# A change to a kernel

A Trainium2 kernel in raw Bass. Each change is traced through the code before it is run; then its result is given, and at the end why.

## The inputs

From the reference program:

~~~python
kernel_name = 'mk_gps_d1_gnn_r8_a1f707'
~~~

The reference program's inputs, by name, type and shape:

~~~text
x: float32 [1250, 512]
src: int32 [40000]
dst: int32 [40000]
edge_attr_20: float32 [40000, 20]
edge_attr_3: float32 [40000, 3]
edge_weight: float32 [40000]
L0_gnn_W_in2f_s: float32 [128, 128]
L0_gnn_W_in2f_v: float32 [128, 128]
L0_gnn_Wf1: float32 [20, 128]
L0_gnn_bf1: float32 [128]
L0_gnn_Wf2: float32 [128, 768]
L0_gnn_bf2: float32 [768]
L0_gnn_W1_s: float32 [256, 128]
L0_gnn_W1_v: float32 [256, 128]
L0_gnn_W2_s: float32 [128, 128]
L0_gnn_W2_v: float32 [128, 128]
L0_mix_Wq: float32 [512, 512]
L0_mix_bq: float32 [512]
L0_mix_Wk: float32 [512, 512]
L0_mix_bk: float32 [512]
L0_mix_Wv: float32 [512, 512]
L0_mix_bv: float32 [512]
L0_mix_Wo: float32 [512, 512]
L0_mix_bo: float32 [512]
L0_mix_gamma: float32 [512]
L0_mix_beta: float32 [512]
L0_ffn_router_w: float32 [8, 512]
L0_ffn_w_gate: float32 [8, 512, 1024]
L0_ffn_w_up: float32 [8, 512, 1024]
L0_ffn_w_down: float32 [8, 1024, 512]
~~~

## The kernel

This version passes the check below. Parts that the changes do not touch are left out, as marked.

~~~python
from contextlib import ExitStack
import concourse.bass as bass
from concourse import mybir
import numpy as np
F32 = mybir.dt.float32
BF16 = mybir.dt.bfloat16
I32 = mybir.dt.int32
U32 = mybir.dt.uint32
ALU = mybir.AluOpType
ACT = mybir.ActivationFunctionType
AX = mybir.AxisListType
P = 128
N, D = 1250, 512
NC_, CR = 10, 125
DJ = D // P
E = 40000
EP, EC = 125, 320
assert EP * EC == E
EF = E // P
# ... lines 20 to 25 left out
GC = FG * QC
NF = -(-NQ // FG)
W = 32
NG = -(-N // P)
TS = P // W
NB = NG * TS
assert N <= W * NB
DIV_S = 16
DIV_M = -(-2 ** DIV_S // NB)
assert N * DIV_M < 2 ** 24 and all((n * DIV_M) >> DIV_S == n // NB for n in range(N))
# ... lines 36 to 43 left out
SCOLS = -(-SMAX // P)
# ... lines 45 to 52 left out
ZI = len(RUNS)
assert all((NB + (q == RUNS[0][1])) * (w // q - 1) + (q == RUNS[0][1]) <= P for w, q in RUNS)
H = 8
EX, HID = 8, 1024
HM = HID // P
BLK = 128
HALF = BLK // 2
NBLK = 2 * N // BLK + 3 * EX + 2
LOG2 = float(np.log(2.0))
Y0 = float(1.0 / np.sqrt(4.0 * np.pi))
Y1 = float(np.sqrt(3.0 / (4.0 * np.pi)))
# ... lines 64 to 69 left out
C_ID, C_TRI, C_IOTA = 0, P, 2 * P
C_REV = C_IOTA + NB
C_ONE = C_REV + EX
C_TILE = C_ONE + P
C_RANK = C_TILE + SCOLS
NKEEP = C_RANK + P
C_TRI2 = NKEEP
C_PICK = C_TRI2 + P
C_REACH = C_PICK + ZI * NB
C_INV = C_REACH + ZI
C_OWN = C_INV + ZI
C_MASK = C_OWN + ZI
# ... lines 82 to 88 stand in the diff
    c[:, C_TRI:C_TRI + P] = np.triu(np.ones((P, P)), 1)
    c[:, C_IOTA:C_IOTA + NB] = np.arange(NB)
    c[:, C_REV:C_REV + EX] = EX - np.arange(EX)
# ... lines 92 to 98 stand in the diff
    pick = c[:, C_PICK:C_REACH].reshape(P, ZI, NB)
    for d, (w, q) in enumerate(RUNS):
        m = w // q - 1
        b, k = p // m, p % m
        used = b < NB
        pick[p[used], d, b[used]] = 1.0
        c[:, C_REACH + d] = np.where(used, (k + 1) * q, 1)
        c[:, C_OWN + d] = np.where(used, -(k + 1), 0)
        c[:, C_INV + d] = 1.0 / q
        c[:, C_MASK + d] = np.full(P, w - 1, np.int32).view(np.float32)
# ... lines 109 to 117 left out
        self.eng, self.sem, self.n = eng, sem, 0
# ... lines 119 to 125 left out
def gps_layer(nc, t, out):
    ctx = ExitStack()
    with ctx:
        def sb(name, shape, dt=F32):
            return ctx.enter_context(nc.sbuf_tensor(name, shape, dt))
        def sem(name):
            return ctx.enter_context(nc.semaphore(name))
# ... lines 133 to 139 stand in the diff
        const = sb("const", [P, NKEEP])
        ident = const[:, C_ID:C_ID + P]
        xrow = sb("xrow", [P, NC_, D])
        stats = sb("stats", [P, NC_, 6])
        mv = sb("mv", [P, NC_, 2])
        rstd = sb("rstd", [P, NC_])
        small = sb("small", [P, 4])
        st_group = sb("st_group", [1, SCOLS * P // (NS // TS), 8], I32)
        scratch = sb("scratch", [P, TS * SCOLS * P])
        st_tile = scratch[0:1, :].bitcast(I32).rearrange("p (s j) -> p s j", j=TS)
        passes = sb("passes", [1, 1], I32)
        perm = sb("perm", [1, NB], I32)
        pair = sb("pair", [P, 2, NC_, 2])
        slot_f = sb("slot_f", [P, 2, NC_])
        slots = sb("slots", [P, 2, NC_], I32)
        tok_b = sb("tok_b", [P, NC_, 2], BF16)
        starts = sb("starts", [1, 2 * EX + 1], I32)
        bias = sb("bias", [P, D])
        wf2 = sb("wf2", [P, D])
# ... lines 159 to 174 left out
        def wait_alone(eng, s, value):
            eng.wait_ge(s, value)
            eng.sem_inc(passed, 1)
# ... lines 178 to 185 left out
        with ExitStack() as inner:
            def sbi(name, shape, dt=F32):
                return inner.enter_context(nc.sbuf_tensor(name, shape, dt))
            to_i = sbi("to_i", [P, EK], I32)
            sconst = sbi("sconst", [P, NCONST - NKEEP])
            at_i = sbi("at_i", [P, EK], I32)
            at_f = sbi("at_f", [P, EK])
            bk = sbi("bk", [P, EK], BF16)
            from_i = sbi("from_i", [P, EK], I32)
# ... lines 195 to 200 left out
            place = sbi("place", [P, EK], I32)
            tri_b, sel_b, col_b = sbi("tri_b", [P, P], BF16), sbi("sel_b", [P, NB], BF16), sbi("col_b", [P, P + NB - 1], BF16)
            cnt_i, nt, off, end = sbi("edges_i", [P, 1], I32), sbi("nt", [P, 1]), sbi("off", [P, 1]), sbi("end", [P, 1])
# ... lines 204 to 206 left out
            tail_i, rest_i, zero_at = sbi("tail_i", [P, ZI], I32), sbi("rest_i", [P, ZI], I32), sbi("zero_at", [P, ZI], I32)
            nrow = sbi("nrow", [P, 3, NB])
            key_row, key, rank = sbi("key_row", [P // 2, NB]), sbi("key", [P // 2, 1]), sbi("rank", [P // 2, 1])
            beats, order = sbi("beats", [P // 2, NB]), sbi("order", [P // 2, NB])
            sorted_ = sbi("sorted", [P // 2, 3, NB])
            ns, ends, first = sbi("ns", [P, NG]), sbi("ends", [P, NG]), sbi("first", [P, NG])
            past, inside = sbi("past", [P, SCOLS, NG]), sbi("inside", [P, SCOLS, NG])
            tile0, tile1 = sbi("tile0", [P, NG, TS]), sbi("tile1", [P, NG, TS])
            spread = sbi("spread", [P, TS, NG])
# ... lines 216 to 222 stand in the diff
            wf1 = sbi("wf1", [P, QC * P])
            fT = sbi("fT", [P, 2, FG, P])
            soft = sbi("soft", [P, 2, QC * P])
            eq = sbi("eq", [P, 2, QC, W])
            rec = sbi("rec", [P, 3, QC, RECW])
            ks = sbi("ks", [P, 2, D])
            x_space = sbi("x_space", [P, DJ * N + NC_ * D])
            xT = x_space[:, 0:DJ * N].rearrange("p (m n) -> p m n", m=DJ)
            xn = x_space[:, DJ * N:].rearrange("p (c d) -> p c d", c=NC_)
            wq, wk, wv, wo = (sbi(n, [P, DJ, D]) for n in ("wq", "wk", "wv", "wo"))
            rows = sbi("rows", [P, 5, D])
# ... lines 234 to 237 left out
            qT = spare[:, 0:DJ * N].rearrange("p (m n) -> p m n", m=DJ)
            ke = spare[:, DJ * N:DJ * N + 2 * D].rearrange("p (a d) -> p a d", a=2)
            kt_ = sbi("kt_", [P, 2, D])
# ... lines 241 to 261 left out
            var_ready, root_done, mean_s, pe_s = (sem(n_) for n_ in ("var_ready", "norm_root", "norm_done", "turned"))
            turned_copied, table_mm, table_copied, table_out = (
                sem("turned_copied"), sem("table_mm"), sem("table_copied"), [sem("table_out0"), sem("table_out1")])
            load_m, load_q, dump_made, zeros_out = sem("load_m"), sem("load_q"), sem("empty_slots"), sem("zero_rows_out")
# ... lines 266 to 297 left out
            def offsets(eng, g):
                if g == 0:
                    eng.wait_ge(tabs_done, 1)
                return {(g, j): v for j, v in enumerate(read_row(eng, perm[0:1, g * TS:(g + 1) * TS], 0, NB - 1))}
            assert PROJ_END <= NQ
            if True:
                @block.sync
                def _(sp):
                    flat = lambda n: t[n].rearrange("p t -> (p t)")
                    main = lambda n: flat(n)[0:P * EF].rearrange("(p t) -> p t", t=EF)
                    last = lambda n: flat(n)[P * EF:E].rearrange("(p t) -> p t", t=1)
# ... lines 309 to 311 left out
                    sp.dma_start(to_i[:ELAST, EF:EK], last("src")).then_inc(load_s, 16)
                    sp.dma_start(sconst[:], t["consts"][:, NKEEP:]).then_inc(load_c, 16)
                    sp.dma_start(const[:], t["consts"][:, 0:NKEEP]).then_inc(load_c, 16)
                    def edges(g):
                        c0, n_ = g * GC, min(GC, EF - g * GC)
                        sp.dma_start(raw[:, g % 2, 0:n_, :], rows_[0:P * EF, :].rearrange("(p t) r -> p t r", t=EF)[:, c0:c0 + n_, :]).then_inc(raw_in[g % 2], 16)
# ... lines 318 to 323 left out
                    for j in range(QC):
                        sp.dma_start(wf1[j * W:j * W + R, j * P:(j + 1) * P], t["L0_gnn_Wf1"]).then_inc(load_f, 16)
                        sp.dma_start(wf1[j * W + RONE:j * W + RONE + 1, j * P:(j + 1) * P], t["bf1"].rearrange("p o -> o p")).then_inc(load_f, 16)
                    sp.dma_start(from_i[:, 0:EF], main("dst")).then_inc(load_e, 16)
                    sp.dma_start(from_i[:ELAST, EF:EK], last("dst")).then_inc(load_e, 16)
# ... lines 329 to 333 left out
                    for u in range(NQ):
# ... lines 335 to 339 left out
                        if u == KEYS_IN:
# ... lines 341 to 343 left out
                            for i, n in enumerate(("bk", "bv", "bo", "gamma", "beta")):
                                sp.dma_start(rows[:, i, :], t[n].to_broadcast([P, D])).then_inc(load_m, 16)
                        if u == ZEROS_OUT:
                            sp.wait_ge(quad_mm, u)
                            sp.dma_start(z_rows[N:N + P, :], zeros[:, 0:D]).then_inc(zeros_out, 16)
                            sp.dma_start(acc[N:N + P, :], zeros[:, 0:D]).then_inc(zeros_out, 16)
                            sp.wait_ge(dump_made, 1)
                            sp.dma_start(slot_list.rearrange("(p b) o -> p (b o)", p=P), dump[:].rearrange("p b o -> p (b o)")).then_inc(zeros_out, 16)
                        if u == QUERIES_IN:
# ... lines 353 to 356 left out
                            sp.dma_start(bias[:], t["bf2"].to_broadcast([P, D])).then_inc(load_w, 16)
# ... lines 358 to 376 left out
                def _(pool):
# ... lines 378 to 392 left out
                    for d, (_, q) in enumerate(RUNS):
                        nc.gpsimd.indirect_dma_start(out=edge_list.rearrange("(g a) r -> g (a r)", a=q),
                                                     out_offset=bass.IndirectOffsetOnAxis(ap=zero_at[:, d:d + 1].bitcast(U32), axis=0),
                                                     in_=zeros[:, 0:q * RECW], in_offset=None, bounds_check=NT * P // q - 1, oob_is_err=False).then_inc(zeroed, 16)
                    for u in range(NQ):
# ... lines 398 to 402 left out
                        for j in range(min(QC, EK - u * QC)):
                            c = u * QC + j
                            n_ = P if c < EF else ELAST
                            nc.gpsimd.indirect_dma_start(
                                out=edge_list, out_offset=bass.IndirectOffsetOnAxis(ap=place[:n_, c:c + 1].bitcast(U32), axis=0),
                                in_=rec[:n_, u % 3, j, :], in_offset=None).then_inc(placed[u % 3], 16)
                @block.tensor
                def _(pe):
                    def quad(u):
# ... lines 412 to 418 left out
                        nc.tensor.matmul(HP[u % 2][:, 0:k_ * P // W], fT[:k_, g % 2, u % FG, :], wf1[:k_, 0:k_ * P // W], start=True, stop=True).then_inc(quad_mm, 1)
# ... lines 420 to 558 left out
                    nc.tensor.matmul(bank[MM][:, 320:321], sconst[:, C_TRI2 - NKEEP:C_TRI2 - NKEEP + P], nt[:], start=True, stop=True).then_inc(once_mm, 1)
# ... lines 560 to 623 left out
                def _(act):
# ... lines 625 to 629 left out
                    def copy_edges(g):
# ... lines 631 to 637 left out
                        nc.scalar.copy(fT[:, g % 2, 0:n_, :], TQ[:, 0:n_ * P].rearrange("p (i e) -> p i e", e=P)).then_inc(f_done, 1)
# ... lines 639 to 656 left out
                    def copy_table(c):
# ... lines 658 to 660 left out
                        nc.scalar.mul(tab[:CR, c % 2, :], bank[2][:CR, :], float(P) ** -0.5).then_inc(table_copied, 1)
# ... lines 662 to 679 left out
                    def copy_o(c):
# ... lines 681 to 685 left out
                        nc.scalar.copy(aoT[:, c % 2, :, :], bank[2][:, 0:DJ * CR].rearrange("p (j n) -> p j n", j=DJ)).then_inc(o_turned, 1)
# ... lines 687 to 691 left out
                    def copy_final(c):
# ... lines 693 to 695 left out
                        nc.scalar.copy(xc[:, c % 2], bank[2][:, 0:DJ * CR].rearrange("p (j n) -> p j n", j=DJ)).then_inc(x_cols, 1)
# ... lines 697 to 700 left out
                    nc.scalar.copy(sel_b[:], sconst[:, C_SEL - NKEEP:C_SEL - NKEEP + NB]).then_inc(cast_s, 1)
                    act.wait_ge(wf1_clear, 1)
                    for k in range(2):
                        z0, z1 = k * RUNS[0][1] * RECW // 2, (k + 1) * RUNS[0][1] * RECW // 2
                        nc.scalar.activation(zeros[:, z0:z1], half[:, 0:1].to_broadcast([P, z1 - z0]), ACT.Copy, scale=0.0).then_inc(zeros_made, 1)
# ... lines 706 to 738 left out
                def _(dve):
# ... lines 740 to 759 left out
                    def equal(u):
# ... lines 761 to 764 left out
                        nc.vector.tensor_tensor(eq[:, u % 2, 0:n_], iota.to_broadcast([P, n_, W]),
                                                at_f[:, u * QC:u * QC + n_].unsqueeze(2).to_broadcast([P, n_, W]), ALU.is_equal).then_inc(eq_done, 1)
                    def record_known(u):
# ... lines 768 to 775 left out
                        nc.vector.tensor_tensor(r[:, :, RO:RDST].rearrange("p j (v w) -> p j v w", v=4),
                                                eq[:, u % 2, 0:n_].unsqueeze(2).to_broadcast([P, n_, 4, W]),
                                                cc[:, u // FG % 2, u % FG * QC:u % FG * QC + n_, :].unsqueeze(3).to_broadcast([P, n_, 4, W]), ALU.mult).then_inc(hot_done, 1)
# ... lines 779 to 785 left out
                    def position(n_, b, c0, c1):
# ... lines 787 to 789 left out
                        nc.vector.copy_predicated(place_f[:, n_ % 2, c0:c1], member[:, b, c0:c1].bitcast(mybir.dt.uint16),
                                                  PB[n_ % RING][:, 0:c1 - c0]).then_inc(pos_read, 1)
                    def ranks():
                        h_ = P // 2
# ... lines 794 to 824 left out
                    def tables_b():
                        for j in range(SCOLS):
                            pick = inside[:, j, :].unsqueeze(1).to_broadcast([P, TS, NG])
# ... lines 828 to 869 left out
                    def normalise(c):
# ... lines 871 to 879 left out
                        for b in range(2):
                            o = bank[b][:CR, :].rearrange("p (g d) -> p g d", g=2)
                            for g in range(2):
                                h = 4 * b + 2 * g
                                ins = nc.vector.tensor_tensor(
                                    ao[:CR, c % 2, h * 64:(h + 2) * 64].rearrange("p (h d) -> p h d", h=2),
                                    o[:, g, 0:P].rearrange("p (h d) -> p h d", h=2),
                                    den[:CR, c % 2, h:h + 2].unsqueeze(2).to_broadcast([CR, 2, 64]), ALU.mult)
# ... lines 888 to 903 left out
                    def keep_folded(n_):
                        dve.wait_ge(once_mm, TABLES + 1 + n_)
                        if n_ == 0:
                            nc.vector.tensor_copy(kt_[:, 0, 0:3 * P], bank[4][:, 0:3 * P])
                            for w, m in ((routw, DJ), (rout_v, 3)):
                                ins = nc.vector.scalar_tensor_tensor(w[:], bank[5][:, 0:EX].unsqueeze(1).to_broadcast([P, m, EX]), -1.0 / D, w[:], ALU.mult, ALU.add)
# ... lines 910 to 924 left out
                    link(nc.vector.tensor_scalar(at_i[:], to_i[:], float(DIV_M), None, ALU.mult))
                    link(nc.vector.tensor_scalar(at_i[:], at_i[:], DIV_S, None, ALU.arith_shift_right))
                    link(nc.vector.scalar_tensor_tensor(bk[:], at_i[:], float(-NB), to_i[:], ALU.mult, ALU.add))
                    link(nc.vector.memset(bk[ELAST:, EF:EK], -1.0))
                    for b in range(NB):
                        nc.vector.tensor_scalar(member[:, b, :], bk[:], float(b), None, ALU.is_equal).then_inc(member_s, 1)
# ... lines 931 to 939 left out
                    link(nc.vector.tensor_scalar(cnt_i[:], cum[:, EK - 1:EK], float(P - 1), None, ALU.add))
# ... lines 941 to 944 left out
                    link(nc.vector.tensor_scalar(off[:], bank[MM][:, 320:321], float(P), float(P), ALU.mult, ALU.add))
                    nc.vector.tensor_tensor(end[:], off[:], cum[:, EK - 1:EK], ALU.add)
                    link(nc.vector.scalar_tensor_tensor(base_i[:], cum[:], off[:, 0:1], col, ALU.add, ALU.subtract))
                    for k, v in enumerate((nt, off, end)):
                        ins = nc.vector.tensor_scalar(diag[:, k, :], const[:P // 2, C_ID:C_ID + NB], v[:P // 2, 0:1], None, ALU.mult)
# ... lines 950 to 954 left out
                    er_ = bank[MM][:, 328 + 2 * NB:328 + 3 * NB].unsqueeze(1).to_broadcast([P, ZI, NB])
                    link(nc.vector.tensor_tensor(picked[:], sconst[:, C_PICK - NKEEP:C_PICK - NKEEP + ZI * NB].rearrange("p (d b) -> p d b", b=NB), er_, ALU.mult))
                    link(nc.vector.tensor_reduce(tail[:], picked[:], AX.X, ALU.add))
                    link(nc.vector.tensor_scalar(tail_i[:], tail[:], -1.0, None, ALU.mult))
                    link(nc.vector.tensor_tensor(rest_i[:], tail_i[:], sconst[:, C_MASK - NKEEP:C_MASK - NKEEP + ZI].bitcast(I32), ALU.bitwise_and))
                    nc.vector.tensor_tensor(no_run[:], rest_i[:], sconst[:, C_REACH - NKEEP:C_REACH - NKEEP + ZI], ALU.is_lt).then_inc(zero_idx, 1)
# ... lines 961 to 965 left out
                    for u in range(1, NQ + 1):
                        if u < NQ:
                            equal(u)
                        if u >= 2:
                            record_known(u - 1)
# ... lines 971 to 977 stand in the diff
                        if u % FG == 2 and u // FG + 1 < NF:
                            weights_b(u // FG + 1)
                        for b in POS_AT.get(u, ()):
                            position(NB + b, b, CC, EK)
                        if u - 1 in POS_AT and u not in POS_AT:
# ... lines 983 to 1009 left out
                        if u == TABS_AT - 1:
                            dve.wait_ge(once_mm, TABLES_A)
                            nc.vector.tensor_copy(st_tile[:, :, TS - 1], TAB[TS - 1][0:1, 0:SCOLS * P])
                            nc.vector.tensor_scalar(st_group[:, :, 0:NS // TS], TAB[TS][0:1, 0:SCOLS * P].rearrange("p (i u) -> p i u", u=NS // TS), float(NG - 1), None, ALU.min)
# ... lines 1014 to 1023 left out
                        if u == KV_END:
                            diagonal()
                            dve.wait_ge(load_w, 16 * (9 + len(ROUT_PARTS)))
                            a, b = float(2 * P) ** -0.5, float(P) ** -0.5
                            nc.vector.tensor_scalar(w1[:, 0, :], w1[:, 0, :], Y0 * a, None, ALU.mult)
                            nc.vector.tensor_scalar(w1[:, 1, :], w1[:, 1, :], a / float(np.sqrt(3.0)), None, ALU.mult)
# ... lines 1030 to 1051 left out
        halves = [w_ctx.enter_context(nc.sbuf_tensor(n_, [P, max(3 * DJ * HID, NG * 8 * P)], F32)) for n_ in ("shared0", "shared")]
        shared0, shared = halves
        wgate, wup, wdown = ([h_[:, i_ * DJ * HID:(i_ + 1) * DJ * HID].rearrange("p (j h) -> p j h", j=nj) for h_ in halves]
                             for i_, nj in enumerate((DJ, DJ, HM)))
        w_in_s = [sem(f"expert_loaded{u}") for u in range(2)]
        w_views = [(wgate, t["L0_ffn_w_gate"].rearrange("e (j p) h -> p (e j) h", p=P), DJ),
                   (wup, t["L0_ffn_w_up"].rearrange("e (j p) h -> p (e j) h", p=P), DJ),
                   (wdown, t["L0_ffn_w_down"].rearrange("e (m p) d -> p (e m) d", p=P), HM)]
        with ExitStack() as agg_ctx:
            agg = shared[:, 0:NG * 8 * P].rearrange("p (g c) -> p g c", g=NG)
            with ExitStack() as edge_ctx:
# ... lines 1063 to 1065 left out
                G = 8
# ... lines 1067 to 1079 left out
                if True:
                    @block.sync
                    def _(sp):
# ... lines 1083 to 1091 left out
                        def fetch(u, tiles):
                            for j in range(TS):
                                sp.dma_start(er[:, u, j, :], edge_list[bass.ds(tiles[j] * P, P), :]).then_inc(rec_in[u], 16)
# ... lines 1095 to 1105 left out
                    def _(pool):
                        n = n_passes(pool)
                        def gather(k):
                            ix = er[:, k // TS, k % TS, RDST:RDST + 1].bitcast(U32)
                            nc.gpsimd.indirect_dma_start(out=gat[:, k % G, :], out_offset=None, in_=table,
                                                         in_offset=bass.IndirectOffsetOnAxis(ap=ix, axis=0)).then_inc(gathered[k % G], 16)
# ... lines 1112 to 1126 left out
                    def _(act):
                        n = n_passes(act)
                        def copy_hidden(u, st):
                            act.wait_ge(turned_h, st + 1)
                            act.wait_ge(w_mm, st * TS + TS)
                            nc.scalar.copy(hT[:, u % 2, :], TP[u % 2][:]).then_inc(h_done, 1)
                        def seed(k, q):
                            if not (isinstance(q, int) and q < TS):
                                act.wait_ge(made, q * 2 - 2 * (TS - 1))
                            nc.scalar.copy(WP[k % TS][:], bias[:]).then_inc(seeded, 1)
                        def store_sums(st, b):
                            act.wait_ge(summed, st + 3)
                            act.wait_ge(sums_read, st + 1)
                            nc.scalar.copy(agg[:, bass.ds(b, 1), :].rearrange("p b c -> p (b c)"), SUMS).then_inc(sums_read, 1)
# ... lines 1141 to 1187 left out
                    def _(pe):
                        n = n_passes(pe)
                        def turn_hidden(u, st, landed):
                            pe.wait_ge(rec_in[u], landed)
                            for j in range(TS):
                                ins = nc.tensor.transpose(TP[u % 2][:, j * P:(j + 1) * P], er[:, u, j, 0:P], ident)
                            ins.then_inc(turned_h, 1)
# ... lines 1195 to 1298 left out
            with ExitStack() as node_ctx:
# ... lines 1300 to 1309 left out
                m1, m2, mx, dd, mneg = (sbn(n_, [P, NC_]) for n_ in ("m1", "m2", "mx", "dd", "mneg"))
# ... lines 1311 to 1337 left out
                if True:
# ... lines 1339 to 1350 left out
                    def _(pe):
# ... lines 1352 to 1378 left out
                        nc.tensor.matmul(bank[5][:, 0:NC_ * EX], const[:CR, C_ONE:C_ONE + P], by_e, start=True, stop=True).then_inc(p_mm2, 1)
                        nc.tensor.matmul(bank[7][:CR, 0:NC_ * EX], const[:CR, C_TRI:C_TRI + CR], by_e, start=True, stop=True).then_inc(p_mm2, 1)
# ... lines 1381 to 1421 left out
                    def _(dve):
# ... lines 1423 to 1431 left out
                        for k in range(2):
                            nc.vector.tensor_copy(pair[:CR, k, :, 0].bitcast(I32), tok[:CR, :])
# ... lines 1434 to 1458 left out
                        R_ = [CR, NC_, EX]
                        rev = const[:CR, C_REV:C_REV + EX].unsqueeze(1).to_broadcast(R_)
                        def first_max(lg_, m, k):
                            link(nc.vector.tensor_reduce(m[:CR, :], lg_, AX.X, ALU.max))
                            link(nc.vector.tensor_tensor(t1[:CR], lg_, m[:CR, :].unsqueeze(2).to_broadcast(R_), ALU.is_equal))
                            link(nc.vector.tensor_tensor(t2[:CR], t1[:CR], rev, ALU.mult))
                            link(nc.vector.tensor_reduce(mx[:CR, :], t2[:CR], AX.X, ALU.max))
                            link(nc.vector.tensor_tensor(oh[:CR, k], t2[:CR], mx[:CR, :].unsqueeze(2).to_broadcast(R_), ALU.is_equal))
                        lg = prod[:CR, 0]
                        link(nc.vector.tensor_tensor(lg, lsum[:CR], x_log[:CR], ALU.add))
                        first_max(lg, m1, 0)
# ... lines 1470 to 1472 left out
                        link(nc.vector.tensor_tensor(dd[:CR], m2[:CR], m1[:CR], ALU.subtract))
# ... lines 1474 to 1478 left out
                        link(nc.vector.tensor_scalar(cnt_i[:], cnt_f[:], 1.0, float(HALF - 1), ALU.max, ALU.add))
# ... lines 1480 to 1499 left out
                        each = lambda a: a.unsqueeze(1).to_broadcast(R_)
                        link(nc.vector.tensor_tensor(pos[:CR], pos[:CR], each(before[:CR, 0:NC_ * EX:NC_]), ALU.subtract))
                        nc.vector.scalar_tensor_tensor(pos_2[:CR], each(off_e[:CR, :]), float(BLK), pos[:CR], ALU.mult, ALU.add)
# ... lines 1503 to 1505 left out
                        link(nc.vector.scalar_tensor_tensor(pos[:CR], t2[:CR], float(HALF), pos_2[:CR], ALU.mult, ALU.add))
                        link(nc.vector.tensor_tensor(prod[:CR], oh[:CR], pos[:CR].unsqueeze(1).to_broadcast([CR, 2, NC_, EX]), ALU.mult))
                        link(nc.vector.tensor_reduce(slot_f[:CR], prod[:CR], AX.X, ALU.add))
                        nc.vector.tensor_copy(slots[:CR], slot_f[:CR])
                        dve.wait_ge(e_done, 1)
                        link(nc.vector.tensor_scalar(mx[:CR], dd[:CR], 1.0, None, ALU.add))
                        link(nc.vector.reciprocal(pair[:CR, 0, :, 1], mx[:CR]))
                        nc.vector.tensor_tensor(pair[:CR, 1, :, 1], dd[:CR], pair[:CR, 0, :, 1], ALU.mult).then_inc(routed, 1)
        with ExitStack() as inner:
            def sbi(name, shape, dt=F32):
# ... lines 1516 to 1524 stand in the diff
            zN = sbi("zN", [P, DJ, BLK])
            sg = sbi("sg", [P, 2, D])
            hid = sbi("hid", [P, 2, D])
# ... lines 1528 to 1544 stand in the diff
                    return eng.value_load(starts[0:1, LAST_RUN:LAST_RUN + 1], min_val=LAST_RUN, max_val=NBLK)
                @block.sync
                def _(sp):
                    sp.wait_ge(z_in, 32)
                    sp.wait_ge(x2_done, NC_)
                    for c in range(NC_):
# ... lines 1551 to 1553 left out
                    with sp.Fori(0, EX // 2 - 1) as e2:
                        for u in range(2):
                            end = sp.value_load(starts[0:1, bass.ds(e2 * 4 + (2 * u + 2), 1)], min_val=1, max_val=NBLK)
                            wait_alone(sp, y_mm, end)
                            for w, view, nj in w_views:
                                sp.dma_start(w[u][:, :, :], view[:, bass.ds((e2 * 2 + (u + 2)) * nj, nj), :]).then_inc(w_in_s[u], 16)
                    sp.wait_ge(last_in, 16)
                    flat = lambda a: a.rearrange("n d -> (n d)").rearrange("(a b) -> a b", a=80)
                    sp.dma_start(flat(out), flat(acc[0:N, :])).then_inc(stored, 16)
                    sp.wait_ge(stored, 16)
                @block.gpsimd
                def _(pool):
                    nb = n_blocks(pool)
                    pool.sem_inc(turned, 1)
                    def enter(n0, n1):
                        for n_ in range(n0, n1):
                            k, c = n_ // NC_, n_ % NC_
                            nc.gpsimd.indirect_dma_start(
                                out=slot_list, out_offset=bass.IndirectOffsetOnAxis(ap=slots[:CR, k, c:c + 1].bitcast(U32), axis=0),
                                in_=pair[:CR, k, c, :], in_offset=None).then_inc(y_out, 16)
                    def gather(ix):
                        nc.gpsimd.indirect_dma_start(out=zb[:], out_offset=None, in_=z_rows,
                                                     in_offset=bass.IndirectOffsetOnAxis(ap=ix.bitcast(U32), axis=0)).then_inc(z_in, 16)
                    def give(waited):
                        wait_alone(pool, gated, waited)
                        nc.gpsimd.indirect_dma_start(out=acc, out_offset=bass.IndirectOffsetOnAxis(ap=to[:, 0:1].bitcast(U32), axis=0),
                                                     in_=yo[:], in_offset=None, compute_op=ALU.add).then_inc(y_out, 16)
                    pool.wait_ge(routed, PAIRS)
                    enter(0, 2)
                    for u in range(ZB):
                        pool.wait_ge(z_out[u], 16 * len(range(u, NC_, ZB)))
                    pool.wait_ge(ids_found, 1)
                    gather(first_ids[:, 0:1])
                    enter(2, 6)
# ... lines 1588 to 1613 stand in the diff
                def _(pe):
                    def first_tokens(n_):
                        for c in range(NC_):
# ... lines 1617 to 1623 stand in the diff
                    first_tokens(1)
# ... lines 1625 to 1641 stand in the diff
                                                           start=(m == 0), stop=(m == HM - 1), skip_group_check=True)
# ... lines 1643 to 1660 stand in the diff
                    def beside(u):
                        return [(0, HALF, u), (HALF, BLK, 1 - u)]
                    pe.wait_ge(z_in, 16)
# ... lines 1664 to 1669 stand in the diff
                        for u in range(2):
                            run_blocks(at[2 * u], at[2 * u + 1], alone(u))
                            wait_alone(pe, w_in_s[1 - u], e2 * 48 + 48 * (u + 1))
                            run_blocks(at[2 * u + 1], at[2 * u + 2], beside(u))
                    at = read_row(pe, starts[0:1, LAST_RUN - 3:LAST_RUN + 1], 0, NBLK)
                    run_blocks(at[0], at[1], alone(0))
# ... lines 1676 to 1678 left out
                @block.scalar
                def _(act):
                    nb = n_blocks(act)
                    act.wait_ge(z_done, NC_)
                    nc.scalar.activation(rstd[:CR, :], rstd[:CR, :], ACT.Silu)
                    act.sem_inc(y_bank, 1)
# ... lines 1685 to 1694 stand in the diff
                        act.wait_ge(gated, b)
                        nc.scalar.copy(yraw[:], bank[4][:]).then_inc(y_bank, 1)
                        gated_rows(b)
                @block.vector
                def _(dve):
                    nb = n_blocks(dve)
                    def copy_turned(blocks):
                        dve.wait_ge(turned, blocks)
                        nc.vector.tensor_copy(zT[:], zN[:]).then_inc(zt_done, 1)
                    def turn(landed):
                        dve.wait_ge(z_in, landed)
                        for i in range(BLK // W):
                            for q in range(P // W):
                                ins = nc.vector.transpose(zN[q * W:(q + 1) * W, :, i * W:(i + 1) * W],
                                                          zb[i * W:(i + 1) * W, :].rearrange("t (j p) -> t j p", j=DJ)[:, :, q * W:(q + 1) * W])
                        ins.then_inc(turned, 1)
                    def picks(n_):
# ... lines 1712 to 1718 stand in the diff
                        link(nc.vector.tensor_tensor(rank_in[:CR, n_], near[:CR, 0], near[:CR, 1], ALU.add))
                    link = dve_chain.on(dve)
                    link(nc.vector.tensor_scalar(slot_f[:CR], slot_f[:CR], 1.0, None, ALU.add))
                    in_block(0)
                    picks(0)
                    link(nc.vector.tensor_scalar(slot_f[:CR], slot_f[:CR], -float(BLK), 0.0, ALU.add, ALU.max))
                    in_block(1)
                    def read_ids(n_):
                        dve.wait_ge(ids_mm, n_ + 1)
# ... lines 1728 to 1734 stand in the diff
                        dve.wait_ge(y_bank, b + 2)
                        dve.wait_ge(y_out, b * 16 + LISTED)
                        dve.wait_ge(to_in, b * 16 + 16)
                        nc.vector.tensor_scalar(yo[:], yraw[:], to[:, 1:2], None, ALU.mult).then_inc(gated, 1)
                    def block_(b, last):
# ... lines 1740 to 1767 stand in the diff
def kernel(**inputs):
    import concourse.bacc as bacc
    from concourse.bass_utils import run_bass_kernel_spmd
    a = {k: np.asarray(v) for k, v in inputs.items()}
    f32 = a["edge_weight"].dtype
    records = np.concatenate([a["edge_attr_20"], a["edge_weight"][:, None], np.zeros((E, 3), f32), a["edge_attr_3"],
                              np.zeros((E, REC - RY - 3), f32)], axis=1)
    four = lambda w: np.ascontiguousarray(np.stack([w[:, 0, :, 0], w[:, 1, :, 0], w[:, 1, :, 1], w[:, 0, :, 1]], axis=1).reshape(w.shape[0], D))
    host = {
        "consts": constants(), "x": a["x"], "records": records.reshape(EP, EC, REC),
        "src": a["src"].reshape(EP, EC), "dst": a["dst"].reshape(EP, EC),
        "token_cols": np.ascontiguousarray(np.arange(N, dtype=np.int32).reshape(NC_, CR).T),
        "bf1": a["L0_gnn_bf1"].reshape(P, 1), "bf2": four(a["L0_gnn_bf2"][:4 * P].reshape(1, 2, P, 2)),
        "wf2": four(a["L0_gnn_Wf2"][:, :4 * P].reshape(P, 2, P, 2)),
        "w1s": np.ascontiguousarray(a["L0_gnn_W1_s"].reshape(P, 2, P)), "w1v": np.ascontiguousarray(a["L0_gnn_W1_v"].reshape(P, 2, P)),
        "routw": np.ascontiguousarray(a["L0_ffn_router_w"].T.reshape(DJ, P, EX).transpose(1, 0, 2)),
        "wq": _by_component(a["L0_mix_Wq"]), "wk": _by_component(a["L0_mix_Wk"]), "wv": _by_component(a["L0_mix_Wv"]),
        "wo": np.ascontiguousarray(a["L0_mix_Wo"].reshape(DJ, P, D).transpose(1, 0, 2)),
        "bq": np.ascontiguousarray(a["L0_mix_bq"].reshape(DJ, P).T),
    }
    for n in ("bk", "bv", "bo", "gamma", "beta"):
        host[n] = a["L0_mix_" + n].reshape(1, D)
# ... lines 1790 to 1794 left out
    for n, v in host.items():
        v = np.ascontiguousarray(v)
        arrays[f"in_{n}"] = v
        aps[n] = nc.dram_tensor(f"in_{n}", v.shape, mybir.dt.from_np(v.dtype), kind="ExternalInput").ap()
    out = nc.dram_tensor("out_x", (N, D), F32, kind="ExternalOutput").ap()
# ... lines 1800 to 1802 left out
~~~

## The check

Each version is built for the chip and then run in the instruction-level simulator with its race detector on. The run must end, and the outputs must be finite and agree with the reference within bounds. A version can fail by a data race, a semaphore race, a deadlock, NaN or inf, wrong values, a read of memory that it has not written, or a refusal by the build. The simulator fills memory that was never written with NaN and refuses most reads of bytes that still belong to an earlier tile. The race detector takes semaphore waits and drains, with what follows from them, as order. Queue order serves between TensorE's matmuls and transposes, except in the row-tile case below; on another engine it does not order a compute instruction's write after an earlier compute instruction's read, whatever the distance. It also counts as data races, when nothing orders them, two engines on one PSUM bank and 32-partition quadrant, reads included; two matmuls from different row tiles of one tiling mode into one bank and quadrant; and two Pool instructions in which different Q7 cores both read or both write the same 16 partitions, the cores being counted from each operand's start partition. A wait on an engine's compute instruction covers its earlier compute instructions. Most reads of SBUF or PSUM bytes last written under another tensor's name are refused, padding included.

## Change 1, to the kernel above

~~~diff
--- before.py
+++ after.py
@@ -82,7 +82,7 @@
 C_SEL = C_MASK + ZI
 C_COL = C_SEL + NB
 C_DUMP = C_COL + P + NB - 1
-NCONST = C_DUMP + NBLK + 1
+NCONST = C_DUMP + NBLK + 3
 def constants():
     c = np.zeros((P, NCONST), np.float32)
     c[:, C_ID:C_ID + P] = np.eye(P)
@@ -92,7 +92,7 @@
     c[:, C_ONE:C_ONE + P] = 1.0
     c[:, C_TILE:C_RANK] = np.arange(P)[:, None] + P * np.arange(SCOLS)
     c[:, C_RANK:NKEEP] = 1 + np.arange(P)
-    c[:, C_DUMP:] = N + np.arange(P * (NBLK + 1)).reshape(P, NBLK + 1) % P
+    c[:, C_DUMP:] = N + np.arange(P * (NBLK + 3)).reshape(P, NBLK + 3) % P
     half = np.triu(np.ones((P // 2, P // 2)), 1)
     c[:P // 2, C_TRI2:C_TRI2 + P // 2] = c[P // 2:, C_TRI2 + P // 2:C_TRI2 + P] = half
     p = np.arange(P)
@@ -133,7 +133,7 @@
         table = nc.dram_tensor("node_table", (N, D), F32, kind="Internal").ap()
         edge_list = nc.dram_tensor("edge_list", (NT * P, RECW), F32, kind="Internal").ap()
         z_rows = nc.dram_tensor("z_rows", (N + P, D), F32, kind="Internal").ap()
-        slot_list = nc.dram_tensor("slot_list", ((NBLK + 1) * BLK, 2), F32, kind="Internal").ap()
+        slot_list = nc.dram_tensor("slot_list", ((NBLK + 3) * BLK, 2), F32, kind="Internal").ap()
         acc = nc.dram_tensor("out_sums", (N + P, D), F32, kind="Internal").ap()
         psum = ctx.enter_context(nc.psum_tensor("psum", [P, 8 * 512], F32))
         bank = [psum[:, i * 512:(i + 1) * 512] for i in range(8)]
@@ -216,7 +216,7 @@
             tb = sbi("tb", [P, TS + 1, SCOLS])
             t_lo, t_hi = sbi("t_lo", [P, SCOLS, TS]), sbi("t_hi", [P, SCOLS, TS])
             half = sbi("half", [P, 1])
-            dump = sbi("dump", [P, NBLK + 1, 2])
+            dump = sbi("dump", [P, NBLK + 3, 2])
             raw = sbi("raw", [P, 2, GC, REC])
             rsq, rn, rc = sbi("rsq", [P, GC, 3]), sbi("rn", [P, 2, GC]), sbi("rc", [P, GC])
             cc = sbi("cc", [P, 2, GC, TS])
@@ -971,7 +971,7 @@
                             record_hidden(u - 1)
                         if u == 1:
                             link(nc.vector.memset(dump[:], 0.0))
-                            nc.vector.tensor_copy(dump[:, :, 0].bitcast(I32), sconst[:, C_DUMP - NKEEP:C_DUMP - NKEEP + NBLK + 1]).then_inc(dump_made, 1)
+                            nc.vector.tensor_copy(dump[:, :, 0].bitcast(I32), sconst[:, C_DUMP - NKEEP:C_DUMP - NKEEP + NBLK + 3]).then_inc(dump_made, 1)
                             weights_a(1)
                         if u % FG == 0 and u // FG + 1 < NF:
                             weights_a(u // FG + 1)
@@ -1516,9 +1516,9 @@
                 return inner.enter_context(nc.sbuf_tensor(name, shape, dt))
             ids = sbi("ids", [P, 2])
             to = sbi("to", [P, 2])
-            first_ids = sbi("first_ids", [P, 2], I32)
+            first_ids = sbi("first_ids", [P, 3], I32)
             near = sbi("near", [P, 2, NC_])
-            rank_in = sbi("rank_in", [P, 2, NC_])
+            rank_in = sbi("rank_in", [P, 3, NC_])
             pick = sbi("pick", [P, 2, NC_, P], BF16)
             zb = sbi("zb", [P, D])
             zT = sbi("zT", [P, DJ, BLK])
@@ -1528,17 +1528,19 @@
             hidT = sbi("hidT", [P, HM, BLK])
             yo = sbi("yo", [P, D])
             yraw = sbi("yraw", [P, D])
-            sums_in, last_to = sbi("sums_in", [P, D]), sbi("last_to", [P, 2])
+            sums_in = sbi("sums_in", [P, D])
             last_in, last_out = sem("last_sums_loaded"), sem("last_rows_out")
-            ids_in, z_in, turned, zt_done, gu_mm, silu_done, hid_done, hid_turned, hid_copied, y_mm, y_bank, y_out = (sem(n_) for n_ in (
-                "ids_loaded", "tokens_gathered", "tokens_turned", "tokens_copied", "gate_up_mm", "silu_done", "hidden_done", "hidden_turned_b", "hidden_copied_b",
+            ids_in, z_in, turned, zt_done, gu_mm, silu_done, hid_done, hid_turned, y_mm, y_bank, y_out = (sem(n_) for n_ in (
+                "ids_loaded", "tokens_gathered", "tokens_turned", "tokens_copied", "gate_up_mm", "silu_done", "hidden_done", "hidden_turned_b",
                 "down_mm", "down_bank", "down_added"))
             LISTED = 16 * 2 * NC_
-            gated, hid_first, first_turned = sem("gated"), sem("hidden_first"), sem("hidden_first_turned")
+            gated = sem("gated")
             picked_s, ids_mm, ids_found, to_in, stored = (sem(n_) for n_ in (
                 "first_tokens_picked", "first_tokens_mm", "first_tokens_found", "targets_loaded", "stored"))
             if True:
-                GATE, UP, Y, TURNED = (bank[0], bank[2]), (bank[1], bank[3]), bank[4], (bank[7], bank[5])
+                GATE, UP, Y = (bank[0], bank[2]), (bank[1], bank[3]), bank[4]
+                PIECES = ([(0, D)], [(0, D // 2), (D // 2, D)])
+                READY = {0: 1, HM // 2: 2, HM // 2 + HM // 4: 3}
                 LAST_RUN = 2 * EX - 1
                 def n_blocks(eng):
                     eng.wait_ge(routed, STARTS)
@@ -1588,26 +1590,29 @@
                     pool.wait_ge(ids_found, 2)
                     pool.wait_ge(turned, 2)
                     gather(first_ids[:, 1:2])
-                    enter(6, 2 * NC_)
+                    enter(6, 10)
+                    pool.wait_ge(ids_found, 3)
+                    pool.wait_ge(turned, 3)
+                    gather(first_ids[:, 2:3])
+                    enter(10, 2 * NC_)
                     pool.wait_ge(y_out, LISTED)
+                    pool.dma_start(to[:], slot_list[0:BLK, :]).then_inc(to_in, 16)
+                    pool.wait_ge(to_in, 16)
                     pool.wait_ge(acc_in, 16 * NC_)
-                    with pool.Fori(2, nb + 1) as b:
-                        wait_alone(pool, turned, b + 1)
-                        pool.dma_start(ids[:], slot_list[bass.ds(b * BLK, BLK), :]).then_inc(ids_in, 16)
-                        wait_alone(pool, y_out, b * 16 + (LISTED - 32))
-                        pool.dma_start(to[:], slot_list[bass.ds(b * BLK - 2 * BLK, BLK), :]).then_inc(to_in, 16)
-                        wait_alone(pool, ids_in, b * 16 - 16)
+                    with pool.Fori(1, nb) as b:
+                        give(b + 1)
+                        wait_alone(pool, turned, b + 3)
+                        pool.dma_start(ids[:], slot_list[bass.ds(b * BLK + 2 * BLK, BLK), :]).then_inc(ids_in, 16)
+                        wait_alone(pool, y_out, b * 16 + LISTED)
+                        pool.dma_start(to[:], slot_list[bass.ds(b * BLK, BLK), :]).then_inc(to_in, 16)
+                        wait_alone(pool, ids_in, b * 16)
                         gather(ids[:, 0:1])
-                        wait_alone(pool, to_in, b * 16 - 16)
-                        give(b)
-                    pool.dma_start(last_to[:], slot_list[bass.ds(nb * BLK - BLK, BLK), :]).then_inc(to_in, 16)
-                    wait_alone(pool, to_in, nb * 16)
-                    wait_alone(pool, y_out, nb * 16 + (LISTED - 16))
+                        wait_alone(pool, to_in, b * 16 + 16)
                     nc.gpsimd.indirect_dma_start(out=sums_in[:], out_offset=None, in_=acc,
-                                                 in_offset=bass.IndirectOffsetOnAxis(ap=last_to[:, 0:1].bitcast(U32), axis=0)).then_inc(last_in, 16)
+                                                 in_offset=bass.IndirectOffsetOnAxis(ap=to[:, 0:1].bitcast(U32), axis=0)).then_inc(last_in, 16)
                     wait_alone(pool, gated, nb + 1)
                     pool.wait_ge(stored, 16)
-                    nc.gpsimd.indirect_dma_start(out=out, out_offset=bass.IndirectOffsetOnAxis(ap=last_to[:, 0:1].bitcast(U32), axis=0),
+                    nc.gpsimd.indirect_dma_start(out=out, out_offset=bass.IndirectOffsetOnAxis(ap=to[:, 0:1].bitcast(U32), axis=0),
                                                  in_=yo[:], in_offset=None, bounds_check=N - 1, oob_is_err=False).then_inc(last_out, 16)
                     pool.wait_ge(last_out, 16)
                 @block.tensor
@@ -1617,7 +1622,7 @@
                             if c % (NC_ // 2) == 0:
                                 pe.wait_ge(picked_s, 2 * n_ + 1 + c // (NC_ // 2))
                             for k in range(2):
-                                ins = nc.tensor.matmul(bank[5 + n_][:, 0:1], pick[:CR, n_, c, :], tok_b[:CR, c, k:k + 1],
+                                ins = nc.tensor.matmul(bank[5 + n_][:, 0:1], pick[:CR, n_ % 2, c, :], tok_b[:CR, c, k:k + 1],
                                                        start=(c == 0 and k == 0), stop=(c == NC_ - 1 and k == 1))
                         ins.then_inc(ids_mm, 1)
                     first_tokens(0)
@@ -1625,17 +1630,12 @@
                     pe.wait_ge(routed, STARTS)
                     def run_blocks(first, end, parts):
                         with pe.Fori(first, end) as b:
-                            def hidden(dest, w, h_):
+                            def hidden(dest, w, h_, lo_c, hi_c):
                                 for j in range(DJ):
                                     for lo, hi, u in parts:
-                                        ins = nc.tensor.matmul(dest[lo:hi, :], zT[:, j, lo:hi], w[u][:, j, h_ * D:(h_ + 1) * D],
+                                        ins = nc.tensor.matmul(dest[lo:hi, lo_c:hi_c], zT[:, j, lo:hi], w[u][:, j, h_ * D + lo_c:h_ * D + hi_c],
                                                                start=(j == 0), stop=(j == DJ - 1), skip_group_check=True)
                                 ins.then_inc(gu_mm, 1)
-                            def turn_hidden(h_):
-                                pe.wait_ge(hid_done, b + 1)
-                                for q in range(DJ):
-                                    ins = nc.tensor.transpose(TURNED[h_][:, q * BLK:(q + 1) * BLK], hid[:, h_, q * P:(q + 1) * P], ident)
-                                ins.then_inc(hid_turned, 1)
                             def down(m):
                                 for lo, hi, u in parts:
                                     ins = nc.tensor.matmul(Y[lo:hi, :], hidT[:, m, lo:hi], wdown[u][:, m, :],
@@ -1643,18 +1643,14 @@
                                 if m == HM - 1:
                                     ins.then_inc(y_mm, 1)
                             pe.wait_ge(zt_done, b + 1)
-                            hidden(GATE[0], wgate, 0)
-                            hidden(UP[0], wup, 0)
-                            hidden(GATE[1], wgate, 1)
-                            hidden(UP[1], wup, 1)
-                            pe.wait_ge(first_turned, b + 1)
+                            for h_ in range(2):
+                                hidden(GATE[h_], wgate, h_, 0, D)
+                                for c0, c1 in PIECES[h_]:
+                                    hidden(UP[h_], wup, h_, c0, c1)
                             pe.wait_ge(y_bank, b + 1)
-                            for m in range(HM // 2 - 1):
-                                down(m)
-                            turn_hidden(1)
-                            down(HM // 2 - 1)
-                            pe.wait_ge(hid_copied, b + 1)
-                            for m in range(HM // 2, HM):
+                            for m in range(HM):
+                                if m in READY:
+                                    pe.wait_ge(hid_turned, b * len(READY) + READY[m])
                                 down(m)
                     def alone(u):
                         return [(0, BLK, u)]
@@ -1664,6 +1660,7 @@
                     for j in range(DJ):
                         ins = nc.tensor.transpose(Y[:, j * BLK:(j + 1) * BLK], zb[:, j * P:(j + 1) * P], ident)
                     ins.then_inc(turned, 1)
+                    first_tokens(2)
                     pe.wait_ge(w_in_s[0], 48)
                     with pe.Fori(0, EX // 2 - 1) as e2:
                         at = read_row(pe, starts[0:1, bass.ds(e2 * 4, 5)], 0, NBLK)
@@ -1685,10 +1682,8 @@
                     act.sem_inc(gated, 1)
                     def gated_rows(b):
                         for h_ in range(2):
-                            act.wait_ge(gu_mm, b * 4 + (2 * h_ + 1))
+                            act.wait_ge(gu_mm, b * 5 + (2 * h_ + 1))
                             nc.scalar.activation(sg[:, h_, :], GATE[h_][:], ACT.Silu).then_inc(silu_done, 1)
-                        act.wait_ge(hid_turned, b + 1)
-                        nc.scalar.copy(hidT[:, DJ:HM, :], TURNED[1][:].rearrange("p (q n) -> p q n", q=DJ)).then_inc(hid_copied, 1)
                     gated_rows(0)
                     with act.Fori(1, nb) as b:
                         act.wait_ge(y_mm, b)
@@ -1712,7 +1707,7 @@
                         for h_ in range(2):
                             c0, c1 = h_ * NC_ // 2, (h_ + 1) * NC_ // 2
                             R_ = [CR, c1 - c0, P]
-                            nc.vector.tensor_tensor(pick[:CR, n_, c0:c1, :], const[:CR, C_RANK:C_RANK + P].unsqueeze(1).to_broadcast(R_),
+                            nc.vector.tensor_tensor(pick[:CR, n_ % 2, c0:c1, :], const[:CR, C_RANK:C_RANK + P].unsqueeze(1).to_broadcast(R_),
                                                     rank_in[:CR, n_, c0:c1].unsqueeze(2).to_broadcast(R_), ALU.is_equal).then_inc(picked_s, 1)
                     def in_block(n_):
                         link(nc.vector.scalar_tensor_tensor(near[:CR], slot_f[:CR], float(BLK), slot_f[:CR], ALU.is_le, ALU.mult))
@@ -1728,7 +1723,10 @@
                         nc.vector.tensor_copy(first_ids[:, n_:n_ + 1], bank[5 + n_][:, 0:1]).then_inc(ids_found, 1)
                     read_ids(0)
                     picks(1)
+                    link(nc.vector.tensor_scalar(slot_f[:CR], slot_f[:CR], -float(BLK), 0.0, ALU.add, ALU.max))
+                    in_block(2)
                     read_ids(1)
+                    picks(2)
                     dve.wait_ge(turned, 2)
                     nc.vector.tensor_copy(zT[:], Y[:].rearrange("p (j n) -> p j n", j=DJ)).then_inc(zt_done, 1)
                     def gate(b):
@@ -1740,28 +1738,28 @@
                         if last is not None:
                             gate(last)
                         dve.wait_ge(zt_done, b + 1)
+                        turn(b * 16 + 32)
+                        if last is None:
+                            read_ids(2)
                         for h_ in range(2):
                             dve.wait_ge(silu_done, b * 2 + (h_ + 1))
-                            dve.wait_ge(gu_mm, b * 4 + (2 * h_ + 2))
-                            ins = nc.vector.tensor_tensor(hid[:, h_, :], sg[:, h_, :], UP[h_][:], ALU.mult)
-                            if h_ == 0:
-                                ins.then_inc(hid_first, 1)
-                                dve.wait_ge(hid_first, b + 1)
+                            for q_, (c0, c1) in enumerate(PIECES[h_]):
+                                dve.wait_ge(gu_mm, b * 5 + (2 * h_ + q_ + 2))
+                                nc.vector.tensor_tensor(hid[:, h_, c0:c1], sg[:, h_, c0:c1], UP[h_][:, c0:c1], ALU.mult).then_inc(hid_done, 1)
+                                dve.wait_ge(hid_done, b * len(READY) + (h_ + q_ + 1))
+                                m0, m1 = h_ * DJ + c0 // P, h_ * DJ + c1 // P
                                 for i in range(BLK // W):
                                     for q in range(P // W):
-                                        ins = nc.vector.transpose(hidT[q * W:(q + 1) * W, 0:DJ, i * W:(i + 1) * W],
-                                                                  hid[i * W:(i + 1) * W, 0, :].rearrange("t (j p) -> t j p", j=DJ)[:, :, q * W:(q + 1) * W])
-                                ins.then_inc(first_turned, 1)
-                            else:
-                                ins.then_inc(hid_done, 1)
-                        turn(b * 16 + 32)
+                                        ins = nc.vector.transpose(hidT[q * W:(q + 1) * W, m0:m1, i * W:(i + 1) * W],
+                                                                  hid[i * W:(i + 1) * W, h_, c0:c1].rearrange("t (j p) -> t j p", j=m1 - m0)[:, :, q * W:(q + 1) * W])
+                                ins.then_inc(hid_turned, 1)
                         copy_turned(b + 3)
                     block_(0, None)
                     with dve.Fori(1, nb) as b:
                         block_(b, b - 1)
                     dve.wait_ge(last_in, 16)
                     dve.wait_ge(y_mm, nb)
-                    nc.vector.scalar_tensor_tensor(yo[:], bank[4][:], last_to[:, 1:2], sums_in[:], ALU.mult, ALU.add).then_inc(gated, 1)
+                    nc.vector.scalar_tensor_tensor(yo[:], bank[4][:], to[:, 1:2], sums_in[:], ALU.mult, ALU.add).then_inc(gated, 1)
         blocks.close()
 def _by_component(w):
     return np.ascontiguousarray(np.stack([w[:P]] + [w[P + i::3] for i in range(3)], axis=1))
~~~

### Trace

1. The diff, in order.
- Constants, `slot_list`, `dump`: `NBLK + 1` becomes `NBLK + 3`, with NBLK = 19 + 24 + 2 = 45, so 48 blocks.
- `first_ids` becomes [P,3] and `rank_in` [P,3,NC_]; `pick` keeps two slots.
- `last_to`, `hid_copied`, `hid_first`, `first_turned` and `TURNED` go. `PIECES` and `READY` come in.
- Pool: a third early gather, `to` loaded ahead, a new loop 1..nb-1, and the tail on `to`.
- PE: `pick[n_ % 2]`, `first_tokens(2)` into bank 7, `hidden` over column ranges (five `gu_mm` per block), no PE transposes, three `hid_turned` waits.
- ScalarE: `gu_mm` stride 5, its copy into `hidT` removed.
- VectorE: `picks(2)`, `read_ids(2)`, `turn` moved ahead of the gating, pieces for `hid`, transposes for all of `hidT`.

2. Shapes. The `slot_list` store takes 128 x 48 rows of 2, which equals 48 x 128. The last `ids` load is at b = nb-1, rows (nb+1)*128 to (nb+2)*128. With nb at most 45 it ends at row 47*128, inside 48*128. All those rows were filled by `dump`. Growth is a few dozen bytes per partition; the full sum of the early phase cannot be formed.

3. Third id block. Does `picks(2)` overwrite `pick` slot 0 while PE reads it? `read_ids(0)` waited `ids_mm` 1 beforehand, so `first_tokens(0)` is over. Overwriting `slot_f` lies in the `link` chain. `first_tokens(2)` waits `picked_s` 5 and 6, and writes bank 7, which no block instruction now uses. `read_ids(2)` waits `ids_mm` 3, then releases `ids_found` 3. `rank_in` has a third row for `in_block`.

4. Token gathers. `turned` is 1 from Pool, 2 from PE, 3 from the turn in block 0. Gather 2 waits for 3, so `zb` is free; `z_in` goes to 48. Block 1 turns at 1*16+32 = 48. Pool trip b=1 waits `turned` 4, loads block 3 and raises `z_in` to 64; block 2 waits 64. The turn of block b writes `zN` after `zt_done` b+1, which the preceding copy out of `zN` incremented, so that reuse is ordered.
On the last trip, b = nb-1, a gather for block nb+1 is issued whose `z_in` = (nb+2)*16 nobody waits for. It touches only `zb`, which has no later reader. Whether leaving it in flight at the end is complained of cannot be told from the printed lines.

5. `to` and `yo`. Trip b=1: `give(2)` waits `gated` 2, that is 1 from ScalarE plus gate(0). It scatters block 0, and `y_out` reaches LISTED+16. Only after that wait is `to` reloaded, taking `to_in` to 32. gate(1) waits `y_out` LISTED+16 and `to_in` 32, so neither `yo` nor `to` is touched early. At the last trip `to` holds block nb-1 and `y_out` LISTED+(nb-1)*16 has been met before the `acc` gather. The final VectorE instruction comes behind `last_in`, which follows Pool's `to_in` nb*16. The last `gated` is nb+1, matching `wait_alone(pool, gated, nb + 1)`.

6. Removed waits on `hidT`. Could transposes of block b overwrite what `down` of block b-1 still reads? `gate(b-1)` opens block b and waits `y_bank` b+1; ScalarE raises that after `y_mm` b, after the last `down`. The same chain passes PE's wait for `hid_turned` b*3, so `hid` and `sg` are free too. `READY` gives 1 at m=0, 2 at m=4, 3 at m=6. Pieces write m 0..3, 4..5, 6..7, which fits. The self-wait `hid_done` goes 1, 2, 3 within a block. Each `hid` write is therefore visible to its transposes.

7. Deadlock? In block 0, `turn(32)` needs gather 1, which needs only `ids_found` 2 and `turned` 2, both earlier. `read_ids(2)` needs PE's `first_tokens(2)`, which stands before the weight wait and whose picks came before block 0. Block b's turn needs the gather of trip b-1, which needs `turned` b+2 from block b-1. No cycle appears.

8. `gu_mm` in block 0: GATE[0] is 1, UP[0] 2, GATE[1] 3, UP[1] columns 0..255 4, UP[1] columns 256..511 5. ScalarE waits 1 and 3: `b * 5 + (2 * h_ + 1)`. VectorE waits 2, 4, 5. The numbers agree, and `zT` is overwritten only after 5.

9. Which banks are those? `UP` is `(bank[1], bank[3])`, so both pieces of UP[1] sit in bank 3, one 2 KiB bank of 512 fp32. On PE the second piece follows at once:
`for c0, c1 in PIECES[h_]: hidden(UP[h_], wup, h_, c0, c1)`
with no wait between them. VectorE for h_=1, q_=0 waits `gu_mm` b*5+4, then runs `tensor_tensor(hid[:, 1, 0:256], sg..., UP[1][:, 0:256])`. At that value PE is free to write columns 256..511 of bank 3, over all 128 partitions.
Does anything hold PE back? Its next wait is `y_bank` b+1, after the second piece. `hid_turned` comes later still. Does anything hold VectorE until the second piece ends? Its wait for 5 comes only for q_=1, after the first read. So the read and the four (or eight, when beside) matmuls are unordered, in the same bank and in every quadrant.
Disjoint columns do not help: the Trainium skill's PSUM page says a TensorE write and a VectorE read in one bank and quadrant collide even at different addresses. In the earlier code UP[1] was complete before it was read.

10. Other bank pairs. GATE[0] and UP[0] are banks 0 and 1, while PE goes on to 2 and 3. SiLU of GATE[1] reads bank 2 while PE writes bank 3, and those are different. Bank 4 is guarded by `y_bank`. UP[1] is the only split bank.

11. Weighing. The collision at bank 3 is present on every block, starting with block 0. It follows from waits alone, without depending on data. The unawaited last gather is later and doubtful. The forecast is a data race on PSUM bank 3, between the second-half UP matmuls and VectorE's multiply of the first half.

Verdict before the run: it fails with a data race (chance of passing: 4 in 100).

### Result

The version failed with a data race.

~~~text
PsumBankConflict: PSUM bank conflict (core 0): DVE READ(psum) and the earlier PE WRITE(psum) both use PSUM bank 3, partitions 0-31, and nothing orders them: the earlier instruction is PE instruction #3053 and engine DVE is only synchronized with PE instructions through #3049.
Prior Instruction I-10062 :  PE Matmult out=[dt.float32@psum_set+1792:[[4096, 128], [1, 256]]] in=[dt.float32@shared0_set+7936:[[12288, 128], [1, 256]], dt.float32@zT_set+384:[[512, 128], [1, 128]]] start_tensor_calc=False stop_tensor_calc=True tile_size=(128, 128) tile_position=(0, 0)  update:S[gate_up_mm]++1
Current Instruction I-10643 : DVE TensorTensor wait:S[gate_up_mm]>=4 out=[dt.float32@hid_set+512:[[1024, 128], [1, 256]]] in=[dt.float32@sg_set+512:[[1024, 128], [1, 256]], dt.float32@psum_set+1536:[[4096, 128], [1, 256]]] op=AluOpType.mult  update:S[hidden_done]++1
~~~

## Trying a fix

Step 9 found this. PE #3053, gate_up_mm's fifth increment, writes psum+1792, bank 3 columns 256-511; the DVE read at psum+1536 waits only for 4, which reaches #3049. `PIECES` split the signal without splitting the bank. The second piece needs its own bank, which keeps the early start.

~~~diff
--- before.py
+++ after.py
@@ -1539,5 +1539,5 @@
                 "first_tokens_picked", "first_tokens_mm", "first_tokens_found", "targets_loaded", "stored"))
             if True:
-                GATE, UP, Y = (bank[0], bank[2]), (bank[1], bank[3]), bank[4]
+                GATE, UP, Y = (bank[0], bank[2]), ((bank[1],), (bank[3], bank[5])), bank[4]
                 PIECES = ([(0, D)], [(0, D // 2), (D // 2, D)])
                 READY = {0: 1, HM // 2: 2, HM // 2 + HM // 4: 3}
@@ -1646,6 +1646,6 @@
                             for h_ in range(2):
                                 hidden(GATE[h_], wgate, h_, 0, D)
-                                for c0, c1 in PIECES[h_]:
-                                    hidden(UP[h_], wup, h_, c0, c1)
+                                for q_, (c0, c1) in enumerate(PIECES[h_]):
+                                    hidden(UP[h_][q_], wup, h_, c0, c1)
                             pe.wait_ge(y_bank, b + 1)
                             for m in range(HM):
@@ -1746,5 +1746,5 @@
                             for q_, (c0, c1) in enumerate(PIECES[h_]):
                                 dve.wait_ge(gu_mm, b * 5 + (2 * h_ + q_ + 2))
-                                nc.vector.tensor_tensor(hid[:, h_, c0:c1], sg[:, h_, c0:c1], UP[h_][:, c0:c1], ALU.mult).then_inc(hid_done, 1)
+                                nc.vector.tensor_tensor(hid[:, h_, c0:c1], sg[:, h_, c0:c1], UP[h_][q_][:, c0:c1], ALU.mult).then_inc(hid_done, 1)
                                 dve.wait_ge(hid_done, b * len(READY) + (h_ + q_ + 1))
                                 m0, m1 = h_ * DJ + c0 // P, h_ * DJ + c1 // P
~~~

PE now fills bank 5 while VectorE reads bank 3, and bank 5 is read only after count 5. Its earlier use, the id column of `first_tokens(0)`, is read before `zt_done` reaches 1, which PE awaits before block 0. Each later block's `zt_done` wait frees both banks again. No count or space changes. The remaining doubts are the last gather, whose `z_in` nobody awaits, and left-out lines that may use `UP`; both look small. Chance of passing: 84 in 100.

The patched version passed the check.

The run confirms that two banks for `UP[1]` remove the refusal, and that neither the last gather, whose `z_in` nobody awaits, nor any left-out use of `UP` stops this check; the patched version was not run on a chip. The patch cures the fault and keeps the early start. It gives up bank 5, otherwise idle during the blocks. Waiting for count 5 before the first multiply would also serve, but loses that overlap.

## Why change 1 failed

The deciding rule is that two engines must be ordered on one PSUM bank and 32-partition quadrant, whichever columns they touch; the check applies it, and the Trainium skill's PSUM page states it. Before the change, VectorE waited for `b * 4 + (2 * h_ + 2)`, which came after the whole of `UP[h_]`.

A chip would be harmed when the two overlap: the page reports `PSUM_COLLISION`, status 1004 and mostly wrong data for the reader.

The trace in hindsight. The forecast before the run was right, and step 9 decided it. In step 4 the sentence on `zN` is false for block 0: there `zt_done` 1 comes from the copy out of `Y`, not out of `zN`, and the turn is safe because no printed line uses `zN` before it. Step 4 left one doubt, the last gather that nobody awaits. The patched version still has it, so this check does not object.

To carry over. When one PSUM result is split into pieces so that a reader on another engine may start after the first while the writer goes on, check that the pieces lie in different banks or at least in different 32-partition quadrants, because unordered accesses to disjoint columns of one bank and quadrant can still collide.
